# A change to a kernel

A Trainium2 kernel in raw Bass. Each change is traced through the code before it is run; then its result is given, and at the end why.

## The inputs

From the reference program:

~~~python
kernel_name = 'mk_seq_preln_d2_jaxref_r8_30d22e'
~~~

The reference program's inputs, by name, type and shape:

~~~text
L0_attn_x: float32 [8, 512, 128]
L0_attn_W_pe: float32 [8, 62]
L0_attn_b_pe: float32 [62]
L0_attn_stt_energy: float32 [1, 16, 1, 31]
L0_attn_W_fc: float32 [128, 128]
L0_attn_gamma: float32 [128]
L0_attn_beta: float32 [128]
L0_ffn_w_gate: float32 [352, 128]
L0_ffn_w_up: float32 [352, 128]
L0_ffn_w_down: float32 [128, 352]
L1_attn_qkv_w: float32 [128, 384]
L1_attn_qkv_b: float32 [384]
L1_attn_qn_scale: float32 [8]
L1_attn_qn_bias: float32 [8]
L1_attn_kn_scale: float32 [8]
L1_attn_kn_bias: float32 [8]
L1_attn_ttt_gate: float32 [128, 512]
L1_attn_ttt_val: float32 [128, 512]
L1_attn_ttt_proj: float32 [512, 128]
L1_attn_proj_w: float32 [128, 128]
L1_attn_proj_b: float32 [128]
L1_ffn_Wg: float32 [128, 8]
L1_ffn_bg: float32 [8]
L1_ffn_W1: float32 [8, 128, 512]
L1_ffn_b1: float32 [8, 512]
L1_ffn_W2: float32 [8, 512, 128]
L1_ffn_b2: float32 [8, 128]
~~~

## The kernel

This version passes the check below. Parts that the changes do not touch are left out, as marked.

~~~python
from contextlib import ExitStack
import numpy as np
import concourse.bass as bass
from concourse import mybir
F32 = mybir.dt.float32
I32 = mybir.dt.int32
U32 = mybir.dt.uint32
ALU = mybir.AluOpType
ACT = mybir.ActivationFunctionType
AX = mybir.AxisListType
P = 128
STOP = 99
class Signal:
    def __init__(self, sem, unit, credit):
        self.sem, self.unit, self.credit = sem, unit, credit
    def at(self, count):
        return count * self.unit + self.credit * self.unit
    def again(self, total):
        return Signal(self.sem, self.unit, self.credit + total)
def build(nc, L0_attn_x, L0_attn_W_pe, L0_attn_b_pe, L0_attn_stt_energy, L0_attn_W_fc, L0_attn_gamma,
# ... lines 21 to 24 left out
    NB, L, D = L0_attn_x.shape
    T = NB * L
    NT = T // P
    TPB = L // P
    K = L0_attn_stt_energy.shape[-1]
    H = L0_attn_stt_energy.shape[1]
    HD = D // H
    HG = 4
    KP = 32
    GP = HG * KP
    NG = H // HG
    PAD = K - 1
    LN_EPS, GN_EPS = 1e-5, 1e-6
    with ExitStack() as ctx:
        def sb(name, *shape, dt=F32):
            return ctx.enter_context(nc.sbuf_tensor(name, list(shape), dt))
        def signal(name, unit=1, credit=0):
# ... lines 42 to 47 left out
        bank = [banks[:, i, :] for i in range(8)]
        X = sb("X", P, NT, D)
        XN = sb("XN", P, NT, D)
        ident = sb("ident", P, P)
# ... lines 52 to 55 left out
        w_pe = sb("w_pe", P, 2 * K)
        own_head = sb("own_head", P, H)
        b_dyn = sb("b_dyn", P, 1)
        b_gate = sb("b_gate", P, 1)
        stt = sb("stt", P, NG)
        w_fc = sb("w_fc", P, D)
        w_fcT = sb("w_fcT", P, D)
        gamma = sb("gamma", P, D)
        beta = sb("beta", P, D)
        stats = sb("stats", P, NT, 6)
        mean = sb("mean", P, NT)
        ve = sb("ve", P, NT)
        std = sb("std", P, NT)
# ... lines 69 to 87 left out
        first_in = signal("first_in", 16)
# ... lines 89 to 92 left out
        wfc_grouped = signal("wfc_grouped")
        wfcT_mm = signal("wfcT_mm")
# ... lines 95 to 101 stand in the diff
        NBL = L // BL
        WIN = 2 * BL
        GW = NBL * WIN
        FIRST_TAP = BL - PAD
        assert KP == BL and HG * BL == P and HD * HG == BL and FIRST_TAP >= 0
# ... lines 107 to 116 left out
        ci_diag = view(o, 2, NG, NBL, HG, HD)
# ... lines 118 to 121 left out
        pr = view(o + 2 * L, 2, L)
        en = view(o + 4 * L, 2, L)
# ... lines 124 to 126 left out
        cvT = view(o + 3 * L, L)
# ... lines 128 to 134 left out
        TURN, DYN, GATE, FCB, ACC = 0, (1, 4), (2, 5), 3, (6, 7)
        WQB = (1, 2, 4)
        band_dram = nc.dram_tensor("band_scratch", (NB * NG * P * GW,), F32, kind="Internal").ap()
        X_PARTS = ((0, 2), (2, 5), (5, NB))
        FIRST_TILES = X_PARTS[0][1] * TPB
# ... lines 140 to 143 left out
        diag_zero = signal("diag_zero")
# ... lines 145 to 159 left out
        band_turned = signal("band_turned")
        conv_mm = signal("conv_mm")
# ... lines 162 to 171 stand in the diff
        logits_shifted = signal("logits_shifted")
        shift_ready = signal("shift_ready")
# ... lines 174 to 199 left out
        zeroed = signal("zeroed")
# ... lines 201 to 342 left out
        FCH = FF // P
# ... lines 344 to 355 left out
        before = sb("before", P, P)
# ... lines 357 to 380 left out
        ROW = view(o9, 12, NT)
# ... lines 382 to 388 left out
        minus_half = sb("minus_half", P, TPB)
# ... lines 390 to 400 left out
        rt_made = signal("rt_made")
# ... lines 402 to 439 left out
        piece_in = [x_first.again(1), band_in[0].again(HG * NB), band_in[1].again(HG * NB)]
# ... lines 441 to 449 left out
        def layernorm_stats(src, n0, n1):
            for n in range(n0, n1):
# ... lines 452 to 458 stand in the diff
        def layernorm_ve(dve, r, eps, n0=0, n1=NT):
            dve.wait_ge(ln["stats"].sem, ln["stats"].at(n1))
            base = STEPS_BEFORE[r]
            mean_e, m2_e, mean_o, m2_o = (stats[:, n0:n1, f] for f in (1, 2, 4, 5))
            t0, t1, t2, t3, mu, v_e = (t[:, n0:n1] for t in (rs0, rs1, rs2, rs3, mean, ve))
            v = nc.vector
            v.tensor_tensor(t0, mean_e, mean_o, ALU.add).then_inc(ln["step"].sem, ln["step"].unit)
            dve.wait_ge(ln["step"].sem, ln["step"].at(base + 1))
            v.tensor_tensor(t1, mean_e, mean_o, ALU.subtract).then_inc(ln["step"].sem, ln["step"].unit)
            dve.wait_ge(ln["step"].sem, ln["step"].at(base + 2))
            v.tensor_tensor(t2, m2_e, m2_o, ALU.add).then_inc(ln["step"].sem, ln["step"].unit)
            dve.wait_ge(ln["step"].sem, ln["step"].at(base + 3))
            v.scalar_tensor_tensor(t3, t1, 0.25, t1, ALU.mult, ALU.mult).then_inc(ln["step"].sem, ln["step"].unit)
            dve.wait_ge(ln["step"].sem, ln["step"].at(base + 4))
            v.tensor_scalar(mu, t0, 0.5, None, ALU.mult).then_inc(ln["step"].sem, ln["step"].unit)
            dve.wait_ge(ln["step"].sem, ln["step"].at(base + 5))
            v.scalar_tensor_tensor(t1, t2, 1.0 / D, t3, ALU.mult, ALU.add).then_inc(ln["step"].sem, ln["step"].unit)
            dve.wait_ge(ln["step"].sem, ln["step"].at(base + 6))
            v.tensor_scalar(v_e, t1, eps, None, ALU.add).then_inc(ln["ve"].sem, ln["ve"].unit)
        def layernorm_inv(dve, r, n0=0, n1=NT):
            t0, t1, t2, v_e, root, inv_ = (t[:, n0:n1] for t in (rs0, rs1, rs2, ve, std, rstd))
# ... lines 480 to 487 stand in the diff
            dve.wait_ge(ln["step"].sem, ln["step"].at(base + 9))
            v.tensor_scalar(t1, t2, -0.5, 1.5, ALU.mult, ALU.add).then_inc(ln["step"].sem, ln["step"].unit)
            dve.wait_ge(ln["step"].sem, ln["step"].at(base + 10))
            v.tensor_tensor(inv_, t1, t0, ALU.mult).then_inc(ln["step"].sem, ln["step"].unit)
            dve.wait_ge(ln["step"].sem, ln["step"].at(base + 11))
        def lot_ve(dve, lot, n_stats):
            n0, n1 = LOTS[lot]
            base = lot_steps[0]
            lot_steps[0] += 6
# ... lines 497 to 499 left out
            t0, t1, t2, t3, mu, v_e = (t[:, n0:n1] for t in (rs0, rs1, rs2, rs3, mean, ve))
            v = nc.vector
            v.tensor_tensor(t0, mean_e, mean_o, ALU.add).then_inc(ln["step"].sem, ln["step"].unit)
            v.tensor_tensor(t1, mean_e, mean_o, ALU.subtract).then_inc(ln["step"].sem, ln["step"].unit)
            v.tensor_tensor(t2, m2_e, m2_o, ALU.add).then_inc(ln["step"].sem, ln["step"].unit)
            dve.wait_ge(ln["step"].sem, ln["step"].at(base + 3))
            v.tensor_scalar(mu, t0, 0.5, None, ALU.mult).then_inc(ln["step"].sem, ln["step"].unit)
            v.scalar_tensor_tensor(t3, t1, 0.25, t1, ALU.mult, ALU.mult).then_inc(ln["step"].sem, ln["step"].unit)
            dve.wait_ge(ln["step"].sem, ln["step"].at(base + 5))
            v.scalar_tensor_tensor(t0, t2, 1.0 / D, t3, ALU.mult, ALU.add).then_inc(ln["step"].sem, ln["step"].unit)
            dve.wait_ge(ln["step"].sem, ln["step"].at(base + 6))
            v.tensor_scalar(v_e, t0, eps, None, ALU.add).then_inc(ln["ve"].sem, ln["ve"].unit)
        def lot_root(act, lot):
            n0, n1 = LOTS[lot]
            act.wait_ge(ln["ve"].sem, ln["ve"].at(3 + lot))
            nc.scalar.activation(std[:, n0:n1], ve[:, n0:n1], ACT.Sqrt).then_inc(ln["std"].sem, ln["std"].unit)
        def lot_rstd(dve, lot):
# ... lines 517 to 519 left out
            t0, t1, t2, v_e, root, mu, r, sh = (t[:, n0:n1] for t in (rs0, rs1, rs2, ve, std, mean, rstd, shift))
            v = nc.vector
            dve.wait_ge(ln["std"].sem, ln["std"].at(3 + lot))
            if lot == LN_LAST:
                t0 = root
            else:
                v.reciprocal(t0, root).then_inc(ln["step"].sem, ln["step"].unit)
                dve.wait_ge(ln["step"].sem, ln["step"].at(base + 7))
            v.tensor_tensor(t1, t0, t0, ALU.mult).then_inc(ln["step"].sem, ln["step"].unit)
            dve.wait_ge(ln["step"].sem, ln["step"].at(base + 8))
            v.tensor_tensor(t2, t1, v_e, ALU.mult).then_inc(ln["step"].sem, ln["step"].unit)
            dve.wait_ge(ln["step"].sem, ln["step"].at(base + 9))
            v.tensor_scalar(t1, t2, -0.5, 1.5, ALU.mult, ALU.add).then_inc(ln["step"].sem, ln["step"].unit)
            dve.wait_ge(ln["step"].sem, ln["step"].at(base + 10))
            v.tensor_tensor(r, t1, t0, ALU.mult).then_inc(ln["step"].sem, ln["step"].unit)
            dve.wait_ge(ln["step"].sem, ln["step"].at(base + 11))
            v.scalar_tensor_tensor(sh, mu, -1.0, r, ALU.mult, ALU.mult).then_inc(shift_ready.sem, shift_ready.unit)
        def layernorm_shift(n0=0, n1=NT):
            nc.vector.scalar_tensor_tensor(shift[:, n0:n1], mean[:, n0:n1], -1.0, rstd[:, n0:n1], ALU.mult, ALU.mult).then_inc(shift_ready.sem, shift_ready.unit)
# ... lines 539 to 547 left out
        def layernorm_root(act, r, n0=0, n1=NT):
            act.wait_ge(ln["ve"].sem, ln["ve"].at(CHAIN_OF[r]))
            nc.scalar.activation(std[:, n0:n1], ve[:, n0:n1], ACT.Sqrt).then_inc(ln["std"].sem, ln["std"].unit)
        WQ = w_tmp[:, 0, :].rearrange("p (a b) -> p a b", b=P)
        def weight_levels(dve, part):
            src = WNc[:].rearrange("p a b -> p (a b)").rearrange("p (n k) -> p n k", k=16)
            nb = src.shape[1]
            am, sc, fl, iv, lo = (q_small[:, i, 0:nb] for i in range(5))
            xn, ex, mg, bg = (w_tmp[:, i, :] for i in range(4))
            def by_value(x):
                return x.unsqueeze(2).to_broadcast([P, nb, 16])
            v = nc.vector
            if part == 0:
                dve.wait_ge(consts_in.sem, consts_in.at(n_consts[0]))
                v.tensor_reduce(am, src, AX.X, ALU.max, apply_absolute_value=True).then_inc(fp4_step.sem, fp4_step.unit)
                dve.wait_ge(fp4_step.sem, fp4_step.at(1))
                v.tensor_scalar(sc, am, 1.0 / 6.0, 1e-12, ALU.mult, ALU.max).then_inc(fp4_step.sem, fp4_step.unit)
                dve.wait_ge(fp4_step.sem, fp4_step.at(2))
                v.reciprocal(iv, sc).then_inc(fp4_step.sem, fp4_step.unit)
                dve.wait_ge(fp4_step.sem, fp4_step.at(3))
                v.tensor_scalar(lo, iv, 1.0 - 2.0 ** -23, None, ALU.mult).then_inc(fp4_step.sem, fp4_step.unit)
            elif part == 1:
                dve.wait_ge(fp4_step.sem, fp4_step.at(4))
                v.tensor_tensor(xn.rearrange("p (n k) -> p n k", k=16), src, by_value(lo), ALU.mult).then_inc(fp4_step.sem, fp4_step.unit)
            elif part == 2:
                dve.wait_ge(fp4_step.sem, fp4_step.at(5))
                v.tensor_scalar(ex.bitcast(I32), xn.bitcast(I32), 0x7F800000, None, ALU.bitwise_and).then_inc(fp4_step.sem, fp4_step.unit)
                dve.wait_ge(fp4_step.sem, fp4_step.at(6))
                v.tensor_scalar(mg, ex, 1.0, 1.5 * 2.0 ** 22, ALU.max, ALU.mult).then_inc(fp4_step.sem, fp4_step.unit)
            elif part == 3:
                dve.wait_ge(fp4_step.sem, fp4_step.at(7))
                v.tensor_tensor(bg, xn, mg, ALU.add).then_inc(fp4_step.sem, fp4_step.unit)
                dve.wait_ge(fp4_step.sem, fp4_step.at(8))
                v.tensor_tensor(ex, bg, mg, ALU.subtract).then_inc(fp4_step.sem, fp4_step.unit)
            elif part == 4:
                dve.wait_ge(fp4_step.sem, fp4_step.at(9))
                v.tensor_tensor(xn.rearrange("p (n k) -> p n k", k=16), ex.rearrange("p (n k) -> p n k", k=16), by_value(sc), ALU.mult).then_inc(wq_ready.sem, wq_ready.unit)
# ... lines 585 to 669 left out
        def _(sp):
# ... lines 671 to 673 left out
            def const(dst, src):
# ... lines 675 to 687 stand in the diff
                const(w_qkv[:, 0:3 * D], L1_attn_qkv_w)
# ... lines 689 to 698 left out
                sp.wait_ge(zeroed.sem, zeroed.at(4))
# ... lines 700 to 819 left out
        def _(pool):
            pool.iota(inv_count[:], [[1, L]], base=1, channel_multiplier=0, allow_small_or_imprecise_dtypes=True).then_inc(made.sem, made.unit)
            for t in (b_dyn, b_gate, stt):
                pool.memset(t[:], 0.0).then_inc(zeroed.sem, zeroed.unit)
            pool.memset(ident[:], 0.0).then_inc(made.sem, made.unit)
            pool.memset(own_head[:], 1.0).then_inc(made.sem, made.unit)
            pool.memset(ones[:], 1.0).then_inc(made.sem, made.unit)
            for w in (w_dyn, w_gate):
                pool.memset(w[:].rearrange("p g (j k) -> p (g j) k", k=KP)[:, :, K:], 0.0)
            pool.wait_ge(made.sem, made.at(3))
            pool.affine_select(out=ident[:], in_=ident[:], compare_op=ALU.not_equal, fill=1.0, base=0,
                                        pattern=[[-1, P]], channel_multiplier=1).then_inc(made2.sem, made2.unit)
            pool.affine_select(out=own_head[:], in_=own_head[:], compare_op=ALU.is_ge, fill=0.0, base=0,
                                        pattern=[[-HD, H]], channel_multiplier=1).then_inc(made2.sem, made2.unit)
# ... lines 834 to 839 stand in the diff
                pool.tensor_tensor(
                    out=w[:].rearrange("p g (j k) -> p g j k", j=HG)[:, :, :, 0:K],
                    in0=w_pe[:, half * K:(half + 1) * K].unsqueeze(1).unsqueeze(1).to_broadcast([P, NG, HG, K]),
# ... lines 843 to 848 stand in the diff
                    pool.wait_ge(ci_turned.sem, ci_turned.at(b - 1))
                pool.tensor_tensor(out=ciT[:, b % 2, :], in0=cum, in1=inv_count[:], op=ALU.mult).then_inc(averaged.sem, averaged.unit)
# ... lines 851 to 861 stand in the diff
            pool.iota(place_base[:, 0:NE], [[CAP, NE]], base=0, channel_multiplier=0, allow_small_or_imprecise_dtypes=True).then_inc(rt_made.sem, rt_made.unit)
            pool.iota(place_base[:, NE:], [[CAP, NE]], base=REGION + CAP - 1, channel_multiplier=0, allow_small_or_imprecise_dtypes=True).then_inc(rt_made.sem, rt_made.unit)
            pool.memset(place_sign[:, 0:NE], 1.0).then_inc(rt_made.sem, rt_made.unit)
            pool.memset(place_sign[:, NE:], -1.0).then_inc(rt_made.sem, rt_made.unit)
            pool.iota(slot_at[:], [[P, CT]], base=0, channel_multiplier=1, allow_small_or_imprecise_dtypes=True).then_inc(rt_made.sem, rt_made.unit)
            pool.wait_ge(rt_made.sem, rt_made.at(9))
            pool.affine_select(out=before[:], in_=before[:], compare_op=ALU.is_gt, fill=0.0, base=0,
                                          pattern=[[1, P]], channel_multiplier=-1).then_inc(rt_made.sem, rt_made.unit)
            pool.dma_start(w_proj[:, 0:D], L1_attn_proj_w).then_inc(yo_put[0].sem, yo_put[0].unit)
            pool.dma_start(b_proj[:], L1_attn_proj_b.partition_broadcast(P)).then_inc(yo_put[1].sem, yo_put[1].unit)
# ... lines 872 to 888 stand in the diff
                    pool.wait_ge(band_saved[g].sem, band_saved[g].at(b))
                elif g == 0:
# ... lines 891 to 908 stand in the diff
                                   in1=gamma[:].unsqueeze(1).to_broadcast([P, TPB, D]), op=ALU.mult).then_inc(gamma_applied.sem, gamma_applied.unit)
# ... lines 910 to 934 left out
            pool.wait_ge(ln["ve"].sem, ln["ve"].at(3 + LN_LAST))
            pool.tensor_tensor(out=std[:, n0:n1], in0=ve[:, n0:n1], in1=minus_half[:, 0:1].to_broadcast([P, n1 - n0]), op=ALU.pow).then_inc(ln["std"].sem, ln["std"].unit)
# ... lines 937 to 964 left out
            pool.tensor_scalar(aI[:], ident[:], NS_A, None, ALU.mult).then_inc(ns["ident"].sem, ns["ident"].unit)
# ... lines 966 to 974 left out
            pool.iota(XR[:, :, D], [[L, NB], [1, TPB]], base=0, channel_multiplier=TPB, allow_small_or_imprecise_dtypes=True).then_inc(ns["ident"].sem, ns["ident"].unit)
            pool.wait_ge(ns["ident"].sem, ns["ident"].at(2))
# ... lines 977 to 982 left out
            for g in range(1, NB + 2):
                lo, hi = (0 if g <= NB else TPB), (2 * TPB if g >= 2 else TPB)
                if g <= NB:
                    pool.wait_ge(rt["ve"].sem, rt["ve"].at(g))
                if g >= 2:
                    pool.wait_ge(rt["apart"].sem, rt["apart"].at(g - 1))
                if g >= 3:
                    pool.wait_ge(rt["gated"].sem, rt["gated"].at(3 * (g - 2)))
                pool.tensor_tensor(out=powers[:, 2, lo:hi], in0=powers[:, 0, lo:hi], in1=powers[:, 1, lo:hi], op=ALU.pow).then_inc(rt["inv"].sem, rt["inv"].unit)
# ... lines 992 to 994 left out
                if g >= 2:
                    pool.wait_ge(rt["gated"].sem, rt["gated"].at(3 * (g - 1)))
                    pool.wait_ge(rt["xn"].sem, rt["xn"].at(g - 1))
# ... lines 998 to 1003 left out
            with pool.Fori(0, NE // 2) as i:
                for s in range(2):
# ... lines 1006 to 1008 left out
                    for q in range(3):
                        pool.wait_ge(y_scaled.sem, y_scaled.at(6 * i + 3 * s + q + 1))
                        pool.sem_inc(waited.sem, 1)
                        for j in range(4 * q, min(4 * q + 4, CT)):
                            r = P if j < CT - 1 else CL
                            pool.indirect_dma_start(
                                out=out_rows_dram, out_offset=bass.IndirectOffsetOnAxis(ap=y_at[0:r, s, j:j + 1], axis=0),
# ... lines 1016 to 1047 stand in the diff
                else:
                    act.wait_ge(diag_zero.sem, diag_zero.at(1))
                for j in range(HG):
                    rows_ = slice(j * BL, (j + 1) * BL)
# ... lines 1052 to 1082 stand in the diff
            nc.scalar.activation(wguT[:, 1, :], bank[WQB[1]][:, 0:FP], ACT.Copy).then_inc(wqT_ready.sem, wqT_ready.unit)
            nc.scalar.activation(wdT[:].rearrange("p a b -> p (a b)"), bank[WQB[2]][:, 0:FP], ACT.Copy).then_inc(wqT_ready.sem, wqT_ready.unit)
            conv_turned(NB - 1)
# ... lines 1086 to 1163 left out
            def root(g):
# ... lines 1165 to 1202 left out
                    nc.scalar.activation(t_sig[:, q, :], bank[0][:], ACT.Sigmoid).then_inc(tt["sig"].sem, tt["sig"].unit)
# ... lines 1204 to 1221 left out
                nc.scalar.activation(gsm[:, 1, 0:3], bank[0][:, 0:3], ACT.Sqrt).then_inc(ns["root"].sem, ns["root"].unit)
# ... lines 1223 to 1232 left out
                            nc.scalar.activation(nsC[:, m, :], bank[4 + m][:, P:2 * P], ACT.Copy).then_inc(ns["C"].sem, ns["C"].unit)
# ... lines 1234 to 1249 left out
                ins.then_inc(rt["xn"].sem, rt["xn"].unit)
# ... lines 1251 to 1271 left out
            def expert(e, s):
# ... lines 1273 to 1275 left out
                for z, (q, c) in enumerate(ROW_ORDER):
# ... lines 1277 to 1285 left out
        @block.tensor
        def _(pe):
# ... lines 1288 to 1293 stand in the diff
                for j in range(TPB):
# ... lines 1295 to 1300 stand in the diff
                    pe.wait_ge(prod_ready.sem, prod_ready.at(n - 1))
# ... lines 1302 to 1311 stand in the diff
                    t0, t1 = i * BL, min((i + 2) * BL, L)
                    m = nc.tensor.matmul(bank[ACC[b % 2]][rows_, t0:t1], ci_diag[:, b % 2, g, i].rearrange("p j d -> p (j d)"),
# ... lines 1314 to 1319 stand in the diff
                for j in range(TPB):
# ... lines 1321 to 1343 stand in the diff
                for c in range(FC):
                    m = nc.tensor.transpose(bank[t][:, c * P:(c + 1) * P], WQ[:, i * FC + c, :], ident[:])
            m.then_inc(wqT_mm.sem, wqT_mm.unit)
            project(NB - 1)
            pe.wait_ge(res_ready.sem, res_ready.at(NB))
            pe.wait_ge(wqT_ready.sem, wqT_ready.at(3))
            def x_transposes(g, s):
                pe.wait_ge(xq_ready.sem, xq_ready.at(g + 1))
                pe.wait_ge(xqT_ready.sem, xqT_ready.at(g + 1 - 2))
                for j in range(TPB):
                    m = nc.tensor.transpose(bank[s][:, j * P:(j + 1) * P], xq[:, s, j * P:(j + 1) * P], ident[:])
# ... lines 1355 to 1559 left out
                            pe.wait_ge(ns["C"].sem, ns["C"].at(3 * ((NS_ITERS - 1) * r + it) + m + 1))
# ... lines 1561 to 1638 left out
            def expert(e, i, s, last=False):
                pe.wait_ge(w_load[s].sem, w_load[s].at(2 * (i + 1)))
                half = FCH // 2
# ... lines 1642 to 1655 left out
            for q, (c0, c1) in enumerate(PIECES):
# ... lines 1657 to 1659 left out
                for j in range(c0, c1):
                    r = P if j < CT - 1 else CL
                    t = nc.tensor.transpose(bank[q % 2][:, (j % 4) * P:(j % 4) * P + r], bn_l[0:r, 0, j, 0:D], ident[0:r, 0:r])
# ... lines 1663 to 1667 left out
            expert(NE - 1, NE // 2 - 1, 1, last=True)
# ... lines 1669 to 1675 stand in the diff
            layernorm_stats(X, 0, FIRST_TILES)
            layernorm_ve(dve, 0, LN_EPS, 0, FIRST_TILES)
            layernorm_inv(dve, 0, 0, FIRST_TILES)
# ... lines 1679 to 1689 stand in the diff
                    dve.wait_ge(energy_ready.sem, energy_ready.at(n - 1))
                nc.vector.scalar_tensor_tensor(
# ... lines 1692 to 1724 stand in the diff
                for n in range(b * TPB, (b + 1) * TPB):
                    nc.vector.bn_stats(stats[:, n, :], XN[:, n, :]).then_inc(ln["stats"].sem, ln["stats"].unit)
            dve.wait_ge(x_in[0].sem, x_in[0].at(1))
            layernorm_stats(X, FIRST_TILES, X_PARTS[1][1] * TPB)
            scan(0)
# ... lines 1730 to 1764 stand in the diff
                dve.wait_ge(gamma_applied.sem, gamma_applied.at(b + 1))
# ... lines 1766 to 1770 left out
            residual(NB - 1)
# ... lines 1772 to 1794 left out
            for k in range(1, NB):
                more = k >= 2
# ... lines 1797 to 1845 left out
            def unit(g):
                heads = sum_sq[:, g * TPB * NH2:(g + 1) * TPB * NH2]
                root, m0, r0, squared, off, r_sq = (nrm[:, g % 2, k, :] for k in range(6))
# ... lines 1849 to 1886 left out
                    dve.wait_ge(tt["sig"].sem, tt["sig"].at(N + 1))
# ... lines 1888 to 1912 left out
                dve.wait_ge(ns["root"].sem, ns["root"].at(r + 1))
# ... lines 1914 to 1934 left out
                        dve.wait_ge(ns["ident"].sem, ns["ident"].at(1))
# ... lines 1936 to 1939 left out
                        nc.vector.scalar_tensor_tensor(out=nsT[:, m, :], in0=nsA[:, m, :], scalar=NS_B, in1=aI[:], op0=ALU.mult, op1=ALU.add).then_inc(ns["T"].sem, ns["T"].unit)
                    for m in range(3):
                        dve.wait_ge(ns["A2"].sem, ns["A2"].at(z + m + 1))
                        dve.wait_ge(ns["T"].sem, ns["T"].at(z + m + 1))
# ... lines 1944 to 1976 left out
                TT(powers[:, 0, 0:TPB], gs[:, 5, :], gs[:, 6, :], ALU.add).then_inc(rt["ve"].sem, rt["ve"].unit)
# ... lines 1978 to 1987 left out
                    dve.wait_ge(rt["xn"].sem, rt["xn"].at(g))
# ... lines 1989 to 1993 left out
            def choices(g):
                tiles, cs, base = slice(g * TPB, (g + 1) * TPB), rt["choice"], CS * g
                lg, best, pr2 = LG[:, tiles, :], ROW[:, 0, tiles], ge[:, 2]
# ... lines 1997 to 2028 left out
                tiles, gt = slice(g * TPB, (g + 1) * TPB), rt["gated"]
# ... lines 2030 to 2183 left out
~~~

## The check

Each version is built for the chip and then run in the instruction-level simulator with its race detector on. The run must end, and the outputs must be finite and agree with the reference within bounds. A version can fail by a data race, a semaphore race, a deadlock, NaN or inf, wrong values, a read of memory that it has not written, or a refusal by the build. The simulator fills memory that was never written with NaN and refuses most reads of bytes that still belong to an earlier tile. The race detector takes semaphore waits and drains, with what follows from them, as order. Queue order serves between TensorE's matmuls and transposes, except in the row-tile case below; on another engine it does not order a compute instruction's write after an earlier compute instruction's read, whatever the distance. It also counts as data races, when nothing orders them, two engines on one PSUM bank and 32-partition quadrant, reads included; two matmuls from different row tiles of one tiling mode into one bank and quadrant; and two Pool instructions in which different Q7 cores both read or both write the same 16 partitions, the cores being counted from each operand's start partition. A wait on an engine's compute instruction covers its earlier compute instructions. Most reads of SBUF or PSUM bytes last written under another tensor's name are refused, padding included.

## Change 1, to the kernel above

~~~diff
--- before.py
+++ after.py
@@ -95,7 +95,7 @@
         wfcT_ready = signal("wfcT_ready")
         ln = {k: signal(f"ln_{k}") for k in ("stats", "step", "ve", "std", "out")}
         fp4_step = signal("fp4_step")
-        N_FIRST = H + 2 * HG + NG + 1
+        N_FIRST = 1 + 2 * HG + HG + 1
         block = ctx.enter_context(nc.Block())
         n_consts = [0]
         BL = 32
@@ -162,10 +162,6 @@
         cvT_ready = signal("cvT_ready")
         fc = signal("fc")
         res_ready = signal("res_ready")
-        PE_ORDER = "E0 E1 P C0 E2 E3 T C1 C2 C3".split()
-        DVE_ORDER = "ci pr0 bt0 pr1 ro0 mx0 bt1 pr2 ro1 mx1 res pr3 ro2 mx2 scan ro3 mx3 bt2 sm0 sm1 bt3 sm2 sm3 quant".split()
-        ACT_ORDER = "cvT sig0 sig1 en0 sig2 en1 diag sig3 en2 en3 exp0 exp1 exp2 exp3 xn".split()
-        POOL_ORDER = "sub0 sub1 sub2 avg sub3 nm0 nm1 nm2 nm3 beta".split()
         def band_rows(b, g):
             n = NG * b + g
             return band_dram[n * P * GW:(n + 1) * P * GW]
@@ -452,7 +448,7 @@
                 nc.vector.bn_stats(stats[:, n, :], src[:, n, :]).then_inc(ln["stats"].sem, ln["stats"].unit)
         CHAIN_OF = {0: 1, 1: 2}
         STEPS_BEFORE = {0: 0, 1: 11}
-        lot_steps = [22]
+        lot_steps = [21]
         LOTS = [(0, 28), (0, 16), (28, 32), (16, 32), (0, 24), (24, 32)]
         GN_FIRST, LN_FIRST, GN_LAST, LN_LAST, LN3_FIRST, LN3_LAST = range(6)
         assert NT == 32 and NB == 8
@@ -480,8 +476,12 @@
             v = nc.vector
             base = STEPS_BEFORE[r]
             dve.wait_ge(ln["std"].sem, ln["std"].at(CHAIN_OF[r]))
-            v.reciprocal(t0, root).then_inc(ln["step"].sem, ln["step"].unit)
-            dve.wait_ge(ln["step"].sem, ln["step"].at(base + 7))
+            if r:
+                base -= 1
+                t0 = root
+            else:
+                v.reciprocal(t0, root).then_inc(ln["step"].sem, ln["step"].unit)
+                dve.wait_ge(ln["step"].sem, ln["step"].at(base + 7))
             v.tensor_tensor(t1, t0, t0, ALU.mult).then_inc(ln["step"].sem, ln["step"].unit)
             dve.wait_ge(ln["step"].sem, ln["step"].at(base + 8))
             v.tensor_tensor(t2, t1, v_e, ALU.mult).then_inc(ln["step"].sem, ln["step"].unit)
@@ -675,13 +675,11 @@
                 n_consts[0] += 1
                 sp.dma_start(dst, src).then_inc(consts_in.sem, consts_in.unit)
             sp.wait_ge(zeroed.sem, zeroed.at(3))
-            for half, b in enumerate((b_dyn, b_gate)):
-                for j in range(HG):
-                    sp.dma_start(b[j * KP:j * KP + K, :], L0_attn_b_pe[half * K:(half + 1) * K].unsqueeze(1)).then_inc(first_in.sem, first_in.unit)
+            for j in range(HG):
+                sp.dma_start(b_dyn[j * KP:j * KP + K, :], L0_attn_b_pe[0:K].unsqueeze(1)).then_inc(first_in.sem, first_in.unit)
             for j in range(HG):
                 sp.dma_start(stt[j * KP:j * KP + K, :], L0_attn_stt_energy[0, :, 0, :].rearrange("(j g) k -> j k g", j=HG)[j],
                              allow_slow_non_contiguous=True).then_inc(first_in.sem, first_in.unit)
-            sp.dma_start(w_fc[:], L0_attn_W_fc).then_inc(first_in.sem, first_in.unit)
             const(gamma[:], L0_attn_gamma.partition_broadcast(P))
             const(beta[:], L0_attn_beta.partition_broadcast(P))
             def later_consts():
@@ -834,6 +832,8 @@
             pool.wait_ge(made2.sem, made2.at(2))
             pool.affine_select(out=own_head[:], in_=own_head[:], compare_op=ALU.is_ge, fill=0.0, base=HD - 1,
                                         pattern=[[HD, H]], channel_multiplier=-1).then_inc(made2.sem, made2.unit)
+            pool.memset(ci_diag.rearrange("p s g i j d -> p (s g i j d)"), 0.0).then_inc(diag_zero.sem, diag_zero.unit)
+            pool.memset(minus_half[:], -0.5).then_inc(rt_made.sem, rt_made.unit)
             pool.wait_ge(made2.sem, made2.at(3))
             pool.wait_ge(first_in.sem, first_in.at(N_FIRST))
             for half, w in enumerate((w_dyn, w_gate)):
@@ -843,6 +843,8 @@
                     in1=own_head[:].rearrange("p (j g) -> p g j", j=HG).unsqueeze(3).to_broadcast([P, NG, HG, K]),
                     op=ALU.mult).then_inc(made2.sem, made2.unit)
             def average(b):
+                if not 0 <= b < NB:
+                    return
                 pool.wait_ge(scanned.sem, scanned.at(b + 1))
                 if b >= 2:
                     pool.wait_ge(gates.sem, gates.at(NG * (b - 1)))
@@ -851,11 +853,11 @@
             pool.wait_ge(counts_made.sem, counts_made.at(1))
             average(0)
             pool.memset(padded, 0.0).then_inc(pad_zero.sem, pad_zero.unit)
-            average(1)
+            pool.wait_ge(ln["ve"].sem, ln["ve"].at(2))
+            pool.tensor_tensor(out=std[:, FIRST_TILES:], in0=ve[:, FIRST_TILES:], in1=minus_half[:, 0:1].to_broadcast([P, NT - FIRST_TILES]), op=ALU.pow).then_inc(ln["std"].sem, ln["std"].unit)
             pool.memset(WNc[:], 0.0).then_inc(zeroed.sem, zeroed.unit)
             pool.memset(powers[:, 0, TPB:], 2.718281828459045)
             pool.memset(powers[:, 1, 0:TPB], -0.5)
-            pool.memset(minus_half[:], -0.5).then_inc(rt_made.sem, rt_made.unit)
             pool.memset(run[:], 0.0).then_inc(rt_made.sem, rt_made.unit)
             pool.memset(before[:], 1.0).then_inc(rt_made.sem, rt_made.unit)
             pool.iota(code[:], [[-1, NE]], base=NE, channel_multiplier=0, allow_small_or_imprecise_dtypes=True).then_inc(rt_made.sem, rt_made.unit)
@@ -872,17 +874,23 @@
             for s in credited:
                 pool.sem_inc(s.sem, s.unit * s.credit)
             def x_beta(b):
+                if not 0 <= b < NB:
+                    return
                 if b == 0:
                     pool.wait_ge(consts_in.sem, consts_in.at(n_consts[0]))
                 pool.wait_ge(ln["out"].sem, ln["out"].at((b + 1) * TPB))
                 pool.tensor_tensor(out=X[:, b * TPB:(b + 1) * TPB, :], in0=X[:, b * TPB:(b + 1) * TPB, :],
                                    in1=beta[:].unsqueeze(1).to_broadcast([P, TPB, D]), op=ALU.add).then_inc(xbeta_ready.sem, xbeta_ready.unit)
             def less_maximum(b, g):
+                if not 0 <= b < NB:
+                    return
                 n = NG * b + g
                 pool.wait_ge(e_max.sem, e_max.at(n + 1))
                 e = e_rows[:, g, :, 0:K]
                 pool.tensor_tensor(out=e, in0=e, in1=emax[:, g, :].unsqueeze(2).to_broadcast([P, NBL, K]), op=ALU.subtract).then_inc(e_sub.sem, e_sub.unit)
             def normal_weights(b, g):
+                if not 0 <= b < NB:
+                    return
                 n = NG * b + g
                 pool.wait_ge(e_inv.sem, e_inv.at(n + 1))
                 if b:
@@ -891,18 +899,19 @@
                     pool.wait_ge(pad_zero.sem, pad_zero.at(1))
                 pool.tensor_tensor(out=padded[:, g, :].rearrange("p (i w) -> p i w", w=WIN)[:, :, FIRST_TAP:FIRST_TAP + K],
                                    in0=e_rows[:, g, :, 0:K], in1=einv[:, g, :].unsqueeze(2).to_broadcast([P, NBL, K]), op=ALU.mult).then_inc(w_ready.sem, w_ready.unit)
+            less_maximum(0, 0)
+            less_maximum(0, 1)
             for b in range(-1, NB):
-                more = b + 1 < NB
-                for what in POOL_ORDER:
-                    kind, g = what.rstrip("0123"), int(what[-1]) if what[-1] in "0123" else 0
-                    if kind == "sub" and more:
-                        less_maximum(b + 1, g)
-                    elif kind == "nm" and more:
-                        normal_weights(b + 1, g)
-                    elif kind == "avg" and 2 <= b + 2 < NB:
-                        average(b + 2)
-                    elif kind == "beta" and b >= 0:
-                        x_beta(b)
+                average(b + 2)
+                normal_weights(b + 1, 0)
+                normal_weights(b + 1, 1)
+                less_maximum(b + 1, 2)
+                x_beta(b)
+                less_maximum(b + 1, 3)
+                normal_weights(b + 1, 2)
+                normal_weights(b + 1, 3)
+                less_maximum(b + 2, 0)
+                less_maximum(b + 2, 1)
             def times_gamma(b):
                 pool.wait_ge(centred.sem, centred.at((b + 1) * TPB))
                 pool.tensor_tensor(out=XN[:, b * TPB:(b + 1) * TPB, :], in0=XN[:, b * TPB:(b + 1) * TPB, :],
@@ -1016,32 +1025,46 @@
                                 in_=yo[0:r, q, j % 4, :], in_offset=None, bounds_check=T - 1, oob_is_err=False, compute_op=ALU.add).then_inc(yo_put[q].sem, yo_put[q].unit)
         @block.scalar
         def _(act):
-            for h in range(H):
-                act.dma_start(w_pe[h * HD:(h + 1) * HD, :], L0_attn_W_pe).then_inc(first_in.sem, first_in.unit)
+            by_head = bass.AP(L0_attn_W_pe.tensor, L0_attn_W_pe.offset, [[0, H], [2 * K, HD], [1, 2 * K]])
+            act.dma_start(w_pe[:], by_head).then_inc(first_in.sem, first_in.unit)
+            act.wait_ge(zeroed.sem, zeroed.at(3))
+            for j in range(HG):
+                act.dma_start(b_gate[j * KP:j * KP + K, :], L0_attn_b_pe[K:2 * K].unsqueeze(1)).then_inc(first_in.sem, first_in.unit)
+            act.dma_start(w_fc[:], L0_attn_W_fc).then_inc(first_in.sem, first_in.unit)
             layernorm_root(act, 0, 0, FIRST_TILES)
             act.wait_ge(shift_ready.sem, shift_ready.at(1))
             def normalised(b):
+                if not 0 <= b < NB:
+                    return
                 if b == FIRST_TILES // TPB:
                     act.wait_ge(shift_ready.sem, shift_ready.at(2))
                 for n in range(b * TPB, (b + 1) * TPB):
                     nc.scalar.activation(XN[:, n, :], X[:, n, :], ACT.Identity, bias=shift[:, n:n + 1], scale=rstd[:, n:n + 1]).then_inc(ln["out"].sem, ln["out"].unit)
             def gate(b, g):
+                if not 0 <= b < NB:
+                    return
                 n = NG * b + g
                 act.wait_ge(gates.sem, gates.at(n + 1))
                 if n >= 2:
                     act.wait_ge(prod_ready.sem, prod_ready.at(n - 1))
                 nc.scalar.activation(sg[0:GP, g % 2, :], bank[GATE[g % 2]][0:GP, :], ACT.Sigmoid, bias=b_gate[0:GP, :]).then_inc(sig_ready.sem, sig_ready.unit)
             def energy(b, g):
+                if not 0 <= b < NB:
+                    return
                 n = NG * b + g
                 act.wait_ge(prod_ready.sem, prod_ready.at(n + 1))
                 if n >= 2:
                     act.wait_ge(energy_turned.sem, energy_turned.at(n - 1))
                 nc.scalar.activation(en[0:GP, g % 2, :], pr[0:GP, g % 2, :], ACT.Identity, bias=stt[0:GP, g:g + 1]).then_inc(energy_ready.sem, energy_ready.unit)
             def exponentials(b, g):
+                if not 0 <= b < NB:
+                    return
                 act.wait_ge(e_sub.sem, e_sub.at(NG * b + g + 1))
                 w = e_rows[:, g, :, 0:K]
                 nc.scalar.activation(w, w, ACT.Exp).then_inc(e_exp.sem, e_exp.unit)
             def diagonal(b):
+                if not 0 <= b < NB:
+                    return
                 act.wait_ge(ci_turned.sem, ci_turned.at(b + 1))
                 if b >= 2:
                     act.wait_ge(conv_mm.sem, conv_mm.at(NG * (b - 1)))
@@ -1052,31 +1075,34 @@
                     ins = nc.scalar.activation(ci_diag[rows_, b % 2, :, :, j, :], ci_rows[rows_, :].rearrange("p (i g d) -> p g i d", i=NBL, g=NG), ACT.Copy)
                 ins.then_inc(diag_ready.sem, diag_ready.unit)
             def conv_turned(b):
+                if not 0 <= b < NB:
+                    return
                 act.wait_ge(conv_mm.sem, conv_mm.at(NG * (b + 1)))
                 if b:
                     act.wait_ge(fc.sem, fc.at(b))
                 nc.scalar.activation(cvT.rearrange("d (j p) -> d p j", j=TPB), bank[ACC[b % 2]][:].rearrange("d (p j) -> d p j", j=TPB), ACT.Copy).then_inc(cvT_ready.sem, cvT_ready.unit)
             normalised(0)
             normalised(1)
-            layernorm_root(act, 1, FIRST_TILES, NT)
             act.wait_ge(first_in.sem, first_in.at(N_FIRST))
-            nc.scalar.activation(cvT[:, 0:P].rearrange("o (g j d) -> o j g d", j=HG, g=NG), w_fc[:].rearrange("o (j g d) -> o j g d", j=HG, g=NG), ACT.Copy).then_inc(wfc_grouped.sem, wfc_grouped.unit)
             for b in range(-1, NB):
-                more = b + 1 < NB
-                for what in ACT_ORDER:
-                    kind, g = what.rstrip("0123"), int(what[-1]) if what[-1] in "0123" else 0
-                    if kind == "sig" and more:
-                        gate(b + 1, g)
-                    elif kind == "en" and more:
-                        energy(b + 1, g)
-                    elif kind == "exp" and more:
-                        exponentials(b + 1, g)
-                    elif kind == "diag" and more:
-                        diagonal(b + 1)
-                    elif kind == "cvT" and b >= 1:
-                        conv_turned(b - 1)
-                    elif kind == "xn" and b + 3 < NB:
-                        normalised(b + 3)
+                gate(b + 1, 0)
+                energy(b + 1, 0)
+                gate(b + 1, 1)
+                conv_turned(b - 1)
+                if b == -1:
+                    by_group = cvT[:, 0:P].rearrange("o (g j d) -> o j g d", j=HG, g=NG)
+                    nc.scalar.activation(by_group, w_fc[:].rearrange("o (j g d) -> o j g d", j=HG, g=NG), ACT.Copy).then_inc(wfc_grouped.sem, wfc_grouped.unit)
+                gate(b + 1, 2)
+                energy(b + 1, 1)
+                gate(b + 1, 3)
+                exponentials(b + 1, 0)
+                energy(b + 1, 2)
+                exponentials(b + 1, 1)
+                energy(b + 1, 3)
+                diagonal(b + 1)
+                normalised(b + 3)
+                exponentials(b + 1, 2)
+                exponentials(b + 1, 3)
             lot_root(act, GN_FIRST)
             act.wait_ge(wqT_mm.sem, wqT_mm.at(1))
             nc.scalar.activation(wguT[:, 0, :], bank[WQB[0]][:, 0:FP], ACT.Copy).then_inc(wqT_ready.sem, wqT_ready.unit)
@@ -1288,6 +1314,8 @@
             pe.wait_ge(made2.sem, made2.at(1))
             pe.wait_ge(made.sem, made.at(4))
             def turn(b):
+                if not 0 <= b < NB:
+                    return
                 pe.wait_ge(ln["out"].sem, ln["out"].at((b + 1) * TPB))
                 if b:
                     pe.wait_ge(scanned.sem, scanned.at(b))
@@ -1295,6 +1323,8 @@
                     m = nc.tensor.transpose(bank[TURN][:].rearrange("d (p j) -> d j p", j=TPB)[:, j, :], XN[:, b * TPB + j, :], ident[:])
                 m.then_inc(turned.sem, turned.unit)
             def energy_parts(b, g):
+                if not 0 <= b < NB:
+                    return
                 n = NG * b + g
                 pe.wait_ge(averaged.sem, averaged.at(b + 1))
                 if n >= 2:
@@ -1302,10 +1332,12 @@
                 nc.tensor.matmul(bank[DYN[g % 2]][:], w_dyn[:, g, :], ciT[:, b % 2, :], start=True, stop=True)
                 nc.tensor.matmul(bank[GATE[g % 2]][:], w_gate[:, g, :], ciT[:, b % 2, :], start=True, stop=True).then_inc(gates.sem, gates.unit)
             def convolve(b, g):
+                if not 0 <= b < NB:
+                    return
                 n = NG * b + g
                 pe.wait_ge(band_turned.sem, band_turned.at(n + 1))
                 pe.wait_ge(diag_ready.sem, diag_ready.at(b + 1))
-                if g == 0 and b >= 2:
+                if b >= 2:
                     pe.wait_ge(cvT_ready.sem, cvT_ready.at(b - 1))
                 rows_ = slice(g * BL, (g + 1) * BL)
                 for z, i in enumerate([*range(0, NBL, 2), *range(1, NBL, 2)]):
@@ -1314,6 +1346,8 @@
                                          band[:, n % NBAND, BL + i * WIN:BL + i * WIN + t1 - t0], start=z == 0, stop=z == NBL - 1)
                 m.then_inc(conv_mm.sem, conv_mm.unit)
             def project(b):
+                if not 0 <= b < NB:
+                    return
                 pe.wait_ge(cvT_ready.sem, cvT_ready.at(b + 1))
                 if b:
                     pe.wait_ge(res_ready.sem, res_ready.at(b))
@@ -1321,23 +1355,23 @@
                     m = nc.tensor.matmul(bank[FCB][:, j * P:(j + 1) * P], cvT[:, j * P:(j + 1) * P], w_fcT[:], start=True, stop=True)
                 m.then_inc(fc.sem, fc.unit)
             turn(0)
-            turn(1)
-            pe.wait_ge(wfc_grouped.sem, wfc_grouped.at(1))
-            nc.tensor.transpose(bank[ACC[1]][:, 0:P], cvT[:, 0:P], ident[:]).then_inc(wfcT_mm.sem, wfcT_mm.unit)
             pe.wait_ge(made2.sem, made2.at(5))
-            pe.wait_ge(wfcT_ready.sem, wfcT_ready.at(1))
-            for b in range(-1, NB):
-                more = b + 1 < NB
-                for what in PE_ORDER:
-                    kind, g = what[0], int(what[1]) if len(what) > 1 else 0
-                    if kind == "E" and more:
-                        energy_parts(b + 1, g)
-                    elif kind == "T" and 2 <= b + 2 < NB:
-                        turn(b + 2)
-                    elif kind == "C" and b >= 0:
-                        convolve(b, g)
-                    elif kind == "P" and b >= 1:
-                        project(b - 1)
+            for b in range(-2, NB):
+                convolve(b, 0)
+                if b == 0:
+                    pe.wait_ge(wfc_grouped.sem, wfc_grouped.at(1))
+                    nc.tensor.transpose(bank[FCB][:, 0:P], cvT[:, 0:P], ident[:]).then_inc(wfcT_mm.sem, wfcT_mm.unit)
+                if b == 1:
+                    pe.wait_ge(wfcT_ready.sem, wfcT_ready.at(1))
+                project(b - 1)
+                energy_parts(b + 2, 0)
+                energy_parts(b + 2, 1)
+                convolve(b, 1)
+                convolve(b, 2)
+                convolve(b, 3)
+                energy_parts(b + 2, 2)
+                energy_parts(b + 2, 3)
+                turn(b + 3)
             pe.wait_ge(wq_ready.sem, wq_ready.at(1))
             pe.wait_ge(prod_ready.sem, prod_ready.at(NB * NG))
             for i, t in enumerate(WQB):
@@ -1669,7 +1703,6 @@
             pe.wait_ge(ex["bT"].sem, ex["bT"].at(3 * NE))
         @block.vector
         def _(dve):
-            nc.vector.memset(ci_diag.rearrange("p s g i j d -> p (s g i j d)"), 0.0).then_inc(diag_zero.sem, diag_zero.unit)
             dve.wait_ge(made.sem, made.at(1))
             nc.vector.reciprocal(inv_count[:], inv_count[:]).then_inc(counts_made.sem, counts_made.unit)
             dve.wait_ge(x_first.sem, x_first.at(1))
@@ -1679,11 +1712,15 @@
             layernorm_shift(0, FIRST_TILES)
             dve.wait_ge(counts_made.sem, counts_made.at(1))
             def scan(b):
+                if not 0 <= b < NB:
+                    return
                 dve.wait_ge(turned.sem, turned.at(b + 1))
                 if b:
                     dve.wait_ge(averaged.sem, averaged.at(b))
                 nc.vector.tensor_tensor_scan(cum, ones[:, 0:1].to_broadcast([P, L]), bank[TURN][:], 0.0, ALU.mult, ALU.add).then_inc(scanned.sem, scanned.unit)
             def gated(b, g):
+                if not 0 <= b < NB:
+                    return
                 n = NG * b + g
                 dve.wait_ge(sig_ready.sem, sig_ready.at(n + 1))
                 if n >= 2:
@@ -1692,33 +1729,45 @@
                     out=pr[0:GP, g % 2, :], in0=bank[DYN[g % 2]][0:GP, :], scalar=b_dyn[0:GP, :],
                     in1=sg[0:GP, g % 2, :], op0=ALU.add, op1=ALU.mult).then_inc(prod_ready.sem, prod_ready.unit)
             def energy_rows(b, g):
+                if not 0 <= b < NB:
+                    return
                 n = NG * b + g
                 dve.wait_ge(energy_ready.sem, energy_ready.at(n + 1))
                 if b:
                     dve.wait_ge(w_ready.sem, w_ready.at(n - NG + 1))
                 nc.vector.transpose(e_rows[:, g].rearrange("p i k -> p (i k)"), en[:, g % 2, :]).then_inc(energy_turned.sem, energy_turned.unit)
             def row_maximum(b, g):
+                if not 0 <= b < NB:
+                    return
                 n = NG * b + g
                 dve.wait_ge(energy_turned.sem, energy_turned.at(n + 1))
                 nc.vector.tensor_reduce(emax[:, g, :], e_rows[:, g, :, 0:K], AX.X, ALU.max).then_inc(e_max.sem, e_max.unit)
             def weight_sums(b, g):
+                if not 0 <= b < NB:
+                    return
                 n = NG * b + g
                 dve.wait_ge(e_exp.sem, e_exp.at(n + 1))
                 nc.vector.tensor_reduce(esum[:, g, :], e_rows[:, g, :, 0:K], AX.X, ALU.add).then_inc(e_sum.sem, e_sum.unit)
                 dve.wait_ge(e_sum.sem, e_sum.at(n + 1))
                 nc.vector.reciprocal(einv[:, g, :], esum[:, g, :]).then_inc(e_inv.sem, e_inv.unit)
             def rows_of_ci(b):
+                if not 0 <= b < NB:
+                    return
                 dve.wait_ge(averaged.sem, averaged.at(b + 1))
                 if b:
                     dve.wait_ge(diag_ready.sem, diag_ready.at(b))
                 nc.vector.transpose(ci_rows, ciT[:, b % 2, :]).then_inc(ci_turned.sem, ci_turned.unit)
             def turn_band(b, g):
+                if not 0 <= b < NB:
+                    return
                 n = NG * b + g
                 dve.wait_ge(band_in[g].sem, band_in[g].at(HG * (b + 1)))
                 if n >= NBAND:
                     dve.wait_ge(conv_mm.sem, conv_mm.at(n - NBAND + 1))
                 nc.vector.transpose(band[:, n % NBAND, :], landed_w[:, g, :]).then_inc(band_turned.sem, band_turned.unit)
             def residual(b):
+                if not 0 <= b < NB:
+                    return
                 dve.wait_ge(fc.sem, fc.at(b + 1))
                 nc.vector.tensor_tensor(XNB[:, b, :], bank[FCB][:], XNB[:, b, :], ALU.add).then_inc(res_ready.sem, res_ready.unit)
                 dve.wait_ge(res_ready.sem, res_ready.at(b + 1))
@@ -1730,35 +1779,41 @@
             dve.wait_ge(x_in[1].sem, x_in[1].at(1))
             layernorm_stats(X, X_PARTS[1][1] * TPB, NT)
             layernorm_ve(dve, 1, LN_EPS, FIRST_TILES, NT)
-            scan(1)
+            rows_of_ci(0)
             dve.wait_ge(first_in.sem, first_in.at(N_FIRST))
-            dve.wait_ge(wfcT_mm.sem, wfcT_mm.at(1))
-            nc.vector.tensor_copy(w_fcT[:], bank[ACC[1]][:, 0:P]).then_inc(wfcT_ready.sem, wfcT_ready.unit)
             for b in range(-1, NB):
-                more = b + 1 < NB
-                for what in DVE_ORDER:
-                    kind, g = what.rstrip("0123"), int(what[-1]) if what[-1] in "0123" else 0
-                    if kind == "ci" and more:
-                        rows_of_ci(b + 1)
-                    elif kind == "pr" and more:
-                        gated(b + 1, g)
-                    elif kind == "ro" and more:
-                        energy_rows(b + 1, g)
-                    elif kind == "mx" and more:
-                        row_maximum(b + 1, g)
-                    elif kind == "sm" and more:
-                        weight_sums(b + 1, g)
-                    elif kind == "bt" and b >= 0:
-                        turn_band(b, g)
-                    elif kind == "scan" and 2 <= b + 2 < NB:
-                        scan(b + 2)
-                    elif kind == "res" and b >= 1:
-                        residual(b - 1)
-                    elif kind == "quant" and b == -1:
-                        layernorm_inv(dve, 1, FIRST_TILES, NT)
-                        layernorm_shift(FIRST_TILES, NT)
-                    elif kind == "quant" and 1 <= b <= 5:
-                        weight_levels(dve, b - 1)
+                gated(b + 1, 0)
+                turn_band(b, 0)
+                energy_rows(b + 1, 0)
+                gated(b + 1, 1)
+                row_maximum(b + 1, 0)
+                gated(b + 1, 2)
+                energy_rows(b + 1, 1)
+                residual(b - 2)
+                if b == 0:
+                    dve.wait_ge(wfcT_mm.sem, wfcT_mm.at(1))
+                    nc.vector.tensor_copy(w_fcT[:], bank[FCB][:, 0:P]).then_inc(wfcT_ready.sem, wfcT_ready.unit)
+                row_maximum(b + 1, 1)
+                if b == -1:
+                    layernorm_inv(dve, 1, FIRST_TILES, NT)
+                    layernorm_shift(FIRST_TILES, NT)
+                scan(b + 2)
+                gated(b + 1, 3)
+                weight_sums(b + 1, 0)
+                energy_rows(b + 1, 2)
+                weight_sums(b + 1, 1)
+                energy_rows(b + 1, 3)
+                row_maximum(b + 1, 2)
+                turn_band(b, 1)
+                row_maximum(b + 1, 3)
+                turn_band(b, 2)
+                weight_sums(b + 1, 2)
+                turn_band(b, 3)
+                weight_sums(b + 1, 3)
+                if b >= 3:
+                    weight_levels(dve, b - 3)
+                rows_of_ci(b + 2)
+            residual(NB - 2)
             lot_ve(dve, GN_FIRST, 2 * NT - TPB)
             def first_sum(b):
                 dve.wait_ge(xbeta_ready.sem, xbeta_ready.at(b + 1))
~~~

### Trace

1. Hunks in order.
 - `N_FIRST` becomes `1 + 2 * HG + HG + 1`; the order lists go.
 - `lot_steps` goes from 22 to 21. `layernorm_inv` skips the reciprocal for r=1, with `t0 = root`.
 - SP loads only `b_dyn` and `stt`. ACT loads `w_pe` in one DMA, then `b_gate` and `w_fc`.
 - Pool clears `ci_diag` (`diag_zero`) and sets `minus_half` early (`rt_made`). A Pool `pow` writes `std[:, FIRST_TILES:]`, replacing the ACT root. `average(1)` moves into the loop.
 - The loops of Pool, ACT, PE and DVE get fixed orders with range guards.
 - The w_fc transpose moves from bank ACC[1] to FCB (bank 3), and `convolve` waits on `cvT_ready` for every g.

2. `first_in` count. With HG=4: `w_pe` 1, `b_dyn` 4, `b_gate` 4, `stt` 4, `w_fc` 1, so 14. `N_FIRST` = 1+8+4+1 = 14. ACT waits `zeroed.at(3)` before writing `b_gate`, so the Pool memsets are ordered. The count closes.

3. The `w_pe` DMA. The source is `[[0, H], [2 * K, HD], [1, 2 * K]]`, which gives H·HD = 128 rows of 2K, in the old row order. Repeating a source is allowed. The source has three dims against two in `w_pe[:]`; whether the builder asks for equal dims is not printed. Element counts agree and each run is contiguous.

4. Step semaphore of chain 1. `layernorm_ve` for r=1 starts at 11, and its last step increment is 17. In `layernorm_inv`, base becomes 10: t1 gives 18 = base+8, t2 19, t1 20, `inv_` 21 = base+11. Lots start at 21, matching `lot_steps = [21]`. For r=0 nothing moves.
 Values: Pool puts ve^-0.5 in `std`, so `t0 = root` is already the inverse root and the Newton step fits.

5. `ln["std"]` has two incrementers. ACT gives 1. DVE waits for 1 in `layernorm_inv(dve, 0, ...)` before it issues chain 1, whose `ve` reaches 2. Pool waits `ln["ve"].at(2)` and gives 2; DVE waits for 2 before the lots. The increments are ordered.

6. Operands of the Pool `pow`. `ve` comes from DVE through `ve.at(2)`. `minus_half` comes from Pool's own `pool.memset(minus_half[:], -0.5).then_inc(rt_made.sem, ...)`. Which wait orders that write before the read?
 Pool's waits in between are:
 - `made2.at(3)`: its increments come from selects issued before the memset.
 - `first_in.at(14)`: DMAs gated only by `zeroed.at(3)`, earlier than the memset.
 - `counts_made.at(1)`: DVE after `made.at(1)`.
 - `scanned.at(1)`: DVE after `turned.at(1)`; PE's `turn(0)` waits `ln["out"]` (ACT), `made2.at(1)` and `made.at(4)`, the last two earlier Pool work.
 - `ve.at(2)`: DVE after stats, `x_in` and scan(0).
 None reaches the memset.

7. Could a wait on a later Pool instruction cover it? `averaged` (1) is taken by DVE in `rows_of_ci(0)`, issued after `layernorm_ve(dve, 1, ...)`. `made2.at(5)` is taken by PE after `turn(0)`, and its effects (gates, sig_ready) reach DVE only in the loop. `diag_zero` comes from the memset issued just before this one, so a wait on it could not cover it. The `rt_made.at(9)` wait stands after the `pow`. The lines that issue the `x_in` loads are left out, but their natural sources do not involve `minus_half`.
 So the write of `minus_half` and the read by `pow` have only Pool's queue between them: two weight products, `average(0)` and one memset. The Trainium skill, on the GPSIMD engine page, says consecutive Pool instructions are no barrier between cores; here each core reads its own partitions, which softens the chip hazard but adds no semaphore order. The check counts waits and drains as order. The same kernel waits on its own `pad_zero` before writing `padded`, and on `made2.at(3)` before reading `own_head`.

8. Deadlock, first trips. DVE b=-1: gated(0,0), energy_rows(0,0), gated(0,1), row max, gated(0,2) needs `sig_ready` 3. ACT reaches gate(0,2) after gate(0,1), with `prod_ready` 1 satisfied. scan(1) needs `turned` 2; PE issues turn(1) after energy_parts(0,3), which needs `prod_ready` 2, given. gated(0,3) needs `energy_ready` 2, issued before gate(0,3). weight_sums(0,2) needs e_exp 3, hence e_sub 3, after Pool's average(1) (`scanned` 2) and the first two normal_weights. All advance.

9. b=0: PE gets through energy_parts(1,3) (`prod_ready` 6 = gated(1,1)), turn(2), convolve(0,0), then the w_fc transpose. DVE waits `wfcT_mm` after energy_rows(1,1), with turn_band(0,0) already issued. Pool's leading less_maximum(1,1) needs e_max 6, issued before scan(2). Closed.

10. Middle, b=2: PE's project(1) needs `cvT_ready` 2 (ACT conv_turned(1), before gate(3,2)) and `res_ready` 1. DVE's residual(0) follows energy_rows(3,1); energy_parts(3,2) ran in PE's b=1. End, b=7: project(6) needs `res_ready` 6 from residual(5); DVE takes residual(6) after the loop; ACT takes conv_turned(7) after it. No cycle in printed lines.

11. PSUM. The bank 3 transpose is copied by DVE, and PE waits `wfcT_ready` before project(0). Banks 6 and 7: every convolve(b,g) waits `cvT_ready.at(b - 1)`, so the read by conv_turned(b-2) is over. Bank 0: turn(b) waits `scanned.at(b)`. Banks 1, 2, 4 and 5 keep the `prod_ready` waits.

12. SBUF reuse. conv_turned(0) overwrites `cvT` after `conv_mm.at(4)`, which covers the earlier PE transpose. `ciT` is kept by `gates` and `ci_turned`; `e_rows` by `w_ready`; `ci_diag` by `diag_zero` and `conv_mm`. `esum` is rewritten only after `e_inv`, normal_weights and `w_ready`.

13. Weighing. Counts, schedules and banks hold. The one open access is Pool's read of `minus_half` in the new `pow`: its memset's `rt_made` increment is waited for only afterwards. Under the stated order rule this would be met as an unordered write and read on Pool, whatever the schedule. The doubt is whether the detector accepts Pool queue order for a read after a write several instructions back. The forecast is a data race.

Verdict before the run: it fails with a data race (chance of passing: 43 in 100).

### Result

The version failed with a data race.

~~~text
RaceCondition: Single-core race (core 0)
READ(minus_half) without proper synchronization with prior op WRITE(minus_half) which is Pool instruction #19, but this READ is only synchronized with Pool instructions through #17.
Prior Instruction I-684 :  PL Memset out=[dt.float32@minus_half_set:[[4, 128], [1, 4]]] mode=Const constant=3204448256  update:S[rt_made]++1
Current Instruction I-694 :  PL TensorTensor wait:S[ln_ve]>=2 out=[dt.float32@std_set+8:[[32, 128], [1, 24]]] in=[dt.float32@ve_set+8:[[32, 128], [1, 24]], dt.float32@minus_half_set:[[4, 128], [0, 24]]] op=AluOpType.pow  update:S[ln_std]++1
~~~

## Trying a fix

Steps 6 and 7 found it: I-694, the `pow`, reads `minus_half`, written by memset I-684, Pool #19, while its order reaches only #17. A repair needs a wait covering `rt_made`'s first increment, placed before the read; the later `pow` already follows `rt_made.at(9)`.

~~~diff
--- before.py
+++ after.py
@@ -855,4 +855,5 @@
             pool.memset(padded, 0.0).then_inc(pad_zero.sem, pad_zero.unit)
             pool.wait_ge(ln["ve"].sem, ln["ve"].at(2))
+            pool.wait_ge(rt_made.sem, rt_made.at(1))
             pool.tensor_tensor(out=std[:, FIRST_TILES:], in0=ve[:, FIRST_TILES:], in1=minus_half[:, 0:1].to_broadcast([P, NT - FIRST_TILES]), op=ALU.pow).then_inc(ln["std"].sem, ln["std"].unit)
             pool.memset(WNc[:], 0.0).then_inc(zeroed.sem, zeroed.unit)
~~~

The moved memset gives the first of the nine `rt_made` increments that `rt_made.at(9)` later counts, so `rt_made.at(1)` orders it before the read. The other increments are issued behind this wait, so it adds neither a semaphore race nor a cycle, and no count changes. The remaining risk is a fault further on that the first one hid: the three-dimension `w_pe` source was already built, but the reordered loops and views on left-out lines were not fully exercised. Chance of passing: 84 in 100.

The patched version passed the check.

The pass confirms that `rt_made.at(1)` supplies the missing order and that no second fault stood behind it under the check; the patched version was not run on a chip. The patch cures the fault and keeps the whole change. It gives up only the freedom of the `pow` to start before the memset has completed. By the printed lines the memset could instead be issued before the select that `made2.at(3)` waits for, since a wait on a compute instruction covers the engine's earlier compute instructions; this was not run. No hunk was tested alone.

## Why change 1 failed

The rule comes from the check and the message: only waits and drains, with what follows from them, order Pool's write of an operand before Pool's later read; its queue order does not. Before the change ACT's `layernorm_root(act, 1, FIRST_TILES, NT)` made this root without `minus_half`, and the printed `pow` of `LN_LAST` stood behind `rt_made.at(9)`.

On a chip harm is unlikely (not run). Both operands have the same start partition, so each core reads partitions it wrote itself. The GPSIMD page of the Trainium skill names stale reads only across different cores, though it gives no guarantee within one core.

The trace in hindsight. Steps 6 and 7 decided it, and they hold. They leaned on the left-out issue of the `x_in` loads, which step 7 marked.

Recounted: `first_in` 14, steps 17 to 21 in chain 1, `prod_ready` 6 for energy_parts(1,3), `res_ready` 6 for project(6).

The result settles the doubt in step 13: the detector does refuse Pool's queue order for a read after a write. It also closes step 3, since the version built and ran. The patched version keeps the orders of steps 8 to 12 and passed, so the check found no second fault there.

To carry over. When a computation on Pool, or on another engine except TensorE, is moved ahead of an existing wait, or a new one is put there, list for each operand the write on the same engine that made it. Then find a drain, or a wait that covers that write's increment or the increment of a later compute instruction of the same engine. A wait on another engine's increment reaches back only as far as the waits behind that increment do, directly or through further engines.
